# A change to a kernel

A Trainium2 kernel in raw Bass. Each change is traced through the code before it is run; then its result is given, and at the end why.

## The inputs

From the reference program:

~~~python
kernel_name = 'mk_gnn_resnorm_d2_gnn_r8_156d92'
~~~

The reference program's inputs, by name, type and shape:

~~~text
x: float32 [6250, 128]
src: int32 [106250]
dst: int32 [106250]
L0_gnn_W_in: float32 [128, 256]
L0_gnn_b_in: float32 [256]
L0_gnn_router_W: float32 [3, 512, 8]
L0_gnn_router_b: float32 [3, 8]
L0_gnn_weak_W: float32 [3, 4, 256, 256]
L0_gnn_weak_b: float32 [3, 4, 256]
L0_gnn_strong_W1: float32 [3, 4, 256, 512]
L0_gnn_strong_b1: float32 [3, 4, 512]
L0_gnn_strong_W2: float32 [3, 4, 512, 256]
L0_gnn_strong_b2: float32 [3, 4, 256]
L0_gnn_conf_W: float32 [3, 256, 1]
L0_gnn_conf_b: float32 [3, 1]
L0_gnn_W_out: float32 [256, 128]
L0_gnn_b_out: float32 [128]
L1_gnn_W1: float32 [128, 128]
L1_gnn_a_src1: float32 [4, 32]
L1_gnn_a_dst1: float32 [4, 32]
L1_gnn_b1: float32 [128]
L1_gnn_W2: float32 [128, 128]
L1_gnn_a_src2: float32 [1, 128]
L1_gnn_a_dst2: float32 [1, 128]
L1_gnn_b2: float32 [128]
~~~

## The kernel

This version passes the check below. Parts that the changes do not touch are left out, as marked.

~~~python
import concourse.bass as bass
from concourse import mybir
from contextlib import ExitStack
F32 = mybir.dt.float32
BF16 = mybir.dt.bfloat16
I32 = mybir.dt.int32
U32 = mybir.dt.uint32
ALU = mybir.AluOpType
ACT = mybir.ActivationFunctionType
AX = mybir.AxisListType
P = 128
N = 6250
E = 106250
GROUPS = -(-N // P)
NP = GROUPS * P
ET = 832
EP = ET * P
DUMMY = NP
IN, H, LAYERS = 128, 256, 3
LOOPS = 3750
NW, NS = 4, 4
NE = NW + NS
HEADS, HID = 4, 32
HC = HID + 1
GW = HEADS * HC + HEADS
SLOTS = 4
RING = 32
UNITS = RING // SLOTS
RUN = 64
COLS = GROUPS * RUN + RUN
UMAX = (E + GROUPS * 2 * SLOTS + RING) // SLOTS
CAP = UMAX * SLOTS + RUN
STRIDE = 22
HIST = 8
LOWEST = -1.5e38
DUMMY_SCORE = -1.0e38
EPS_LN = 1e-5
EPS_GAT = 1e-16
def w(eng, sem, value):
    if not (isinstance(value, int) and value <= 0):
        eng.wait_ge(sem, value)
def gnn_kernel(nc, x, src, dst, W_in, b_in, router_W, router_b, weak_W, weak_b, strong_W1, strong_b1,
               strong_W2, strong_b2, conf_W, conf_b, W_out, b_out, W1, a_src1, a_dst1, b1, W2, a_src2,
               a_dst2, b2, out):
    ctx = ExitStack()
    with ctx:
        def sb(name, shape, dt=F32):
            return ctx.enter_context(nc.sbuf_tensor(name, shape, dt))
        def sem(name):
            return ctx.enter_context(nc.semaphore(name))
        def dram(name, shape, dt=F32):
            return nc.dram_tensor(name, shape, dt, kind="Internal").ap()
# ... lines 53 to 56 left out
        PART_ROWS = (0, 32, 64)
        h_res = sb("h_res", [P, GROUPS, H])
        x_res = sb("x_res", [P, GROUPS, IN])
# ... lines 60 to 68 left out
        run_raw = wbuf[:, 0:GROUPS * RUN].bitcast(I32).rearrange("p (g k) -> p g k", k=RUN)
        slots_sb = wbuf[:, GROUPS * RUN:GROUPS * RUN + COLS].bitcast(I32)
# ... lines 71 to 109 left out
        cum_at = sb("cum_at", [1, GROUPS + 2], I32)
# ... lines 111 to 135 left out
        part = sb("part", [P, H])
        strong = [sb(f"strong{i}", [P, NS, 4, P]) for i in range(2)]
        weak = sb("weak", [P, NW, H])
        room = [t[:].rearrange("p s c n -> p (s c n)") for t in strong]
# ... lines 140 to 145 left out
        logit = sb("logit", [P, NE + 1])
        top = sb("top", [P, 8])
        top_at = sb("top_at", [P, 8], U32)
        top_f = sb("top_f", [P, 2])
        ex_in = sb("ex_in", [P, 2])
        ex = sb("ex", [P, 2])
        gate_n = sb("gate_n", [P, 4])
        gate_ab = sb("gate_ab", [P, 2, NE])
        gates = sb("gates", [P, NE])
        gates_t = [sb(f"gates_t{i}", [NE, P]) for i in range(2)]
        x1 = [sb(f"x1_{i}", [P, IN]) for i in range(2)]
        x1_t = [sb(f"x1_t{i}", [P, IN]) for i in range(2)]
        ln_st = sb("ln_st", [P, 6])
        ln_of = sb("ln_of", [P, 2])
        ln_mv = sb("ln_mv", [P, GROUPS, 2])
        ln_r = sb("ln_r", [P, 3, GROUPS])
        ad_cur = sb("ad_cur", [P, HEADS])
        score = sb("score", [P, SLOTS + 1, HEADS])
        m_new = sb("m_new", [P, HEADS])
        shifted = sb("shifted", [P, SLOTS + 1, HEADS])
        gacc = sb("gacc", [P, HEADS, HC])
        rden = sb("rden", [P, HEADS])
        def bank(name):
            return ctx.enter_context(nc.psum_tensor(name, [P, 512], F32))
        ps_w1 = [bank("ps_w1a"), bank("ps_w1b")]
        ps_weak = [bank("ps_weak_a"), bank("ps_weak_b")]
        ps_gate = bank("ps_gate")
        ps_moe = bank("ps_moe")
        ps_tr = bank("ps_tr")
        ps_sum = bank("ps_sum")
        acc = ps_sum[:, 0:H]
        s_const, s_ints, s_par, s_xin, s_dummy, s_wts = (sem(n) for n in (
            "s_const", "s_ints", "s_par", "s_xin", "s_dummy", "s_wts"))
        s_keys, s_1h, s_1h_used, s_hist, s_tot, s_pre, s_off, s_offT = (sem(n) for n in (
            "s_keys", "s_1h", "s_1h_used", "s_hist", "s_tot", "s_pre", "s_off", "s_offT"))
        s_bkt, s_bsum, s_bscan, s_below, s_base, s_own, s_rank, s_meta, s_scat, s_perm = (sem(n) for n in (
            "s_bkt", "s_bsum", "s_bscan", "s_below", "s_base", "s_own", "s_rank", "s_meta", "s_scat", "s_perm"))
        s_runs, s_hperm, s_xperm, s_degp, s_degT, s_kmax, s_cumP, s_cum, s_slots, s_slotst, s_long, s_longrun, s_longst = (sem(n) for n in (
            "s_runs", "s_hperm", "s_xperm", "s_degp", "s_degT", "s_kmax", "s_cumP", "s_cum", "s_slots",
            "s_slotst", "s_long", "s_longrun", "s_longst"))
        s_xc, s_xT, s_xTs, s_h0, s_h0s, s_h0st, s_prep, s_prepP = (sem(n) for n in (
            "s_xc", "s_xT", "s_xTs", "s_h0", "s_h0s", "s_h0st", "s_prep", "s_prepP"))
        gathered = [sem(f"gathered{u}") for u in range(UNITS)]
        staged = [sem(f"staged{h}") for h in range(2)]
        half_begun, arrived, round_gathered, ring_free, table_done = (sem(n) for n in (
            "half_begun", "arrived", "round_gathered", "ring_free", "table_done"))
        hcur_ready, agg_ready, opT_ready, opT_copied = sem("hcur_ready"), sem("agg_ready"), sem("opT_ready"), sem("opT_copied")
        logits_ready, logits_copied, top_ready, exp_ready, gates_ready = (sem(n) for n in (
            "logits_ready", "logits_copied", "top_ready", "exp_ready", "gates_ready"))
        w1_ready, relu_ready, gated, w2_ready = sem("w1_ready"), sem("relu_ready"), sem("gated"), sem("w2_ready")
        weak_ready, weak_copied, weak_added = sem("weak_ready"), sem("weak_copied"), sem("weak_added")
        bcast_ready, gatesT_ready, gatesT_copied, h_done = sem("bcast_ready"), sem("gatesT_ready"), sem("gatesT_copied"), sem("h_done")
        hout_ready, houtT_ready, houtT_copied, b_out_ready, z_ready, var_ready, rstd_ready = (sem(n) for n in (
            "hout_ready", "houtT_ready", "houtT_copied", "b_out_ready", "z_ready", "var_ready", "rstd_ready"))
        x1_ready, x1T_ready, x1T_copied, ones_set, row_ready, row_done = (sem(n) for n in (
            "x1_ready", "x1T_ready", "x1T_copied", "ones_set", "row_ready", "row_done"))
        shift_ready, p_ready, neg_ready, nexp_ready, z_done = (sem(n) for n in (
            "shift_ready", "p_ready", "neg_ready", "nexp_ready", "z_done"))
        s_out = sem("s_out")
        block = ctx.enter_context(nc.Block())
        n_par = [0]
        def units_of(eng, g):
            return (eng.value_load(cum[0:1, bass.ds(g, 1)], min_val=0, max_val=UMAX),
                    eng.value_load(cum[0:1, bass.ds(g + 1, 1)], min_val=2, max_val=UMAX))
        def all_units(eng):
            return eng.value_load(cum[0:1, GROUPS:GROUPS + 1], min_val=UNITS, max_val=UMAX)
        WT_DMAS = 2 * 2 + 4 + 1
        PAR_DMAS = 5 + 3 + 4 * LAYERS + 2 * (2 + 2 * HEADS)
        @block.sync
        def _(sp):
            sp.dma_start(dst_i[:], dst.rearrange("(p t) -> p t", p=P)).then_inc(s_ints, 16)
            sp.dma_start(x_res[:], x.rearrange("(g p) n -> p g n", p=P)).then_inc(s_xin, 16)
            sp.wait_ge(s_prep, 1)
            def par(o, i):
                sp.dma_start(o, i).then_inc(s_par, 16)
                n_par[0] += 1
# ... lines 222 to 255 left out
            sp.dma_start(perm[:], meta_tab.rearrange("(p g) c -> p g c", p=P)).then_inc(s_perm, 16)
            sp.wait_ge(s_slots, 1)
            sp.dma_start(slot_tab[:, 0:COLS], slots_sb).then_inc(s_slotst, 16)
            sp.wait_ge(s_long, 1)
            total = all_units(sp)
            bodies = total // UNITS
# ... lines 262 to 286 left out
        def _(pool):
# ... lines 288 to 328 left out
            for g in range(GROUPS):
                pool.indirect_dma_start(out=run_raw[:, g, :], out_offset=None, in_=src.rearrange("(a e) -> a e", a=1),
                                        in_offset=bass.IndirectOffsetOnAxis(ap=perm[:, g, 1:2], axis=1))\
                    .then_inc(gathered[UNITS - 1] if g < SLOTS else s_runs, 16)
            pool.wait_ge(s_h0st, 16 * GROUPS)
            for g in range(GROUPS):
                pool.indirect_dma_start(out=h_res[:, g, :], out_offset=None, in_=hidden_tab[0],
                                        in_offset=bass.IndirectOffsetOnAxis(ap=perm[:, g, 0:1], axis=0)).then_inc(s_hperm, 16)
            pool.wait_ge(s_slotst, 16)
            pool.wait_ge(s_cum, 1)
            most = pool.value_load(cum[0:1, GROUPS + 1:GROUPS + 2], min_val=1, max_val=E)
            with pool.If(most > RUN // SLOTS):
                with pool.Fori(0, GROUPS) as g:
# ... lines 342 to 345 left out
                    with pool.Fori(c0, c1) as c:
# ... lines 347 to 351 left out
                        pool.indirect_dma_start(out=long_raw[:], out_offset=None, in_=src.rearrange("(a e) -> a e", a=1),
                                                in_offset=bass.IndirectOffsetOnAxis(ap=long_idx[:, 0:1], axis=1)).then_inc(s_longrun, 16)
                        pool.wait_ge(s_longrun, c * 16 + 16)
                        nc.gpsimd.tensor_tensor(long_raw[:], long_raw[:], long_dummy[:], ALU.subtract)
                        pool.drain()
# ... lines 357 to 362 left out
                        pool.drain()
                        pool.dma_start(slot_tab[:, bass.ds(c * SLOTS, SLOTS)], long_raw[:]).then_inc(s_longst, 16)
                        nc.gpsimd.tensor_scalar(long_off[:, 0:1], long_off[:, 0:1], float(SLOTS), None, ALU.add)
                        nc.gpsimd.tensor_scalar(long_off[:, 1:2], long_off[:, 1:2], float(-SLOTS), None, ALU.add)
                        pool.wait_ge(s_longst, c * 16 + 16)
            pool.drain().then_inc(s_long, 1)
            pool.wait_ge(s_dummy, 16 * (LAYERS + 4))
            total = all_units(pool)
            bodies = total // UNITS
            for r in range(LAYERS + 2):
# ... lines 373 to 389 left out
                if r == LAYERS - 1:
                    for g in range(GROUPS):
                        pool.indirect_dma_start(out=x_res[:, g, :], out_offset=None, in_=x,
                                                in_offset=bass.IndirectOffsetOnAxis(ap=perm[:, g, 0:1], axis=0)).then_inc(s_xperm, 16)
                for g in range(GROUPS):
                    ids = bass.IndirectOffsetOnAxis(ap=perm[:, g, 0:1], axis=0)
                    if r < LAYERS - 1:
                        pool.wait_ge(h_done, r * GROUPS + g + 1)
                        pool.indirect_dma_start(out=hidden_tab[r + 1], out_offset=ids, in_=h_res[:, g, :], in_offset=None)\
                            .then_inc(table_done, 16)
# ... lines 400 to 410 left out
        def _(dve):
# ... lines 412 to 490 left out
            nc.vector.tensor_copy(deg_p[:], perm[:, :, 2])
            dve.drain().then_inc(s_degp, 1)
            nc.vector.tensor_copy(loop_cap[:], perm[:, :, 0])
            dve.drain()
# ... lines 495 to 499 left out
            nc.vector.reciprocal(rdeg[:], rdeg[:])
            dve.wait_ge(s_degT, 1)
            nc.vector.tensor_reduce(kmax[:], ps_tr[0:GROUPS, 256:384], AX.X, ALU.max)
            dve.drain()
# ... lines 504 to 507 left out
            nc.vector.tensor_copy(kmax[:], kmax_i[:])
            dve.drain().then_inc(s_kmax, 1)
            dve.wait_ge(s_cumP, 1)
            nc.vector.tensor_copy(cum_f[:, 0:GROUPS + 1], ps_sum[0:1, 128:128 + GROUPS + 1])
            nc.vector.tensor_reduce(cum_f[:, GROUPS + 1:GROUPS + 2], ps_sum[0:1, 256:256 + GROUPS], AX.X, ALU.max)
            dve.drain()
            nc.vector.tensor_copy(cum[:], cum_f[:])
            nc.vector.tensor_scalar(cum_at[:], cum_f[:], float(SLOTS), float(COLS - RUN), ALU.mult, ALU.min)
            dve.drain()
            nc.vector.tensor_scalar(cum[:, GROUPS:GROUPS + 1], cum_f[:, GROUPS:GROUPS + 1], float(UNITS - 1), None, ALU.add)
            dve.drain()
            nc.vector.tensor_scalar(cum[:, GROUPS:GROUPS + 1], cum[:, GROUPS:GROUPS + 1], UNITS.bit_length() - 1,
                                    UNITS.bit_length() - 1, ALU.logical_shift_right, ALU.logical_shift_left)
            dve.drain().then_inc(s_cum, 1)
            dve.wait_ge(s_h0s, GROUPS)
            nc.vector.tensor_tensor(run_m.rearrange("p (g k) -> p g k", k=RUN), iota[:, 0:RUN].unsqueeze(1).to_broadcast([P, GROUPS, RUN]),
                                    deg_p[:].unsqueeze(2).to_broadcast([P, GROUPS, RUN]), ALU.is_lt)
            dve.wait_ge(gathered[UNITS - 1], 16 * SLOTS)
            dve.wait_ge(s_runs, 16 * (GROUPS - SLOTS))
            nc.vector.tensor_scalar(run_f, run_raw.rearrange("p g k -> p (g k)"), float(-DUMMY), None, ALU.add)
            dve.drain()
            nc.vector.tensor_tensor(run_f, run_f, run_m, ALU.mult)
            dve.drain()
            nc.vector.tensor_scalar(run_raw.rearrange("p g k -> p (g k)"), run_f, float(DUMMY), None, ALU.add)
            with dve.Fori(0, GROUPS) as g:
                at = dve.value_load(cum_at[0:1, bass.ds(g, 1)], min_val=0, max_val=COLS - RUN)
                dve.drain()
                nc.vector.tensor_copy(slots_sb[:, bass.ds(at, RUN)], run_raw[:, bass.ds(g, 1), :].rearrange("p a k -> p (a k)"))
            dve.drain().then_inc(s_slots, 1)
            total = all_units(dve)
            def aggregate(r, g):
                n = g + r * GROUPS
                c0, c1 = units_of(dve, g)
                dve.drain()
                nc.vector.memset(acc, 0.0)
                with dve.Fori(total * r + c0, total * r + c1) as q:
                    dve.drain()
                    dve.wait_ge(arrived, q + (r + 2))
                    nc.vector.tensor_reduce(part[:], ring[:, bass.ds((q % UNITS) * SLOTS, SLOTS), :].rearrange("p s n -> p n s"),
                                            AX.X, ALU.add).then_inc(ring_free, 1)
                    dve.drain()
                    nc.vector.tensor_tensor(acc, acc, part[:], ALU.add)
                dve.drain()
                w(dve, opT_ready, n)
                nc.vector.tensor_scalar(agg[:], acc, rdeg[:, bass.ds(g, 1)], None, ALU.mult).then_inc(agg_ready, 1)
            def gate_experts(r, g, odd):
                n = g + r * GROUPS
                dve.wait_ge(bcast_ready, n + 1)
                for s in range(NS):
                    dve.wait_ge(relu_ready, n * NS + (s + 1))
                    nc.vector.tensor_tensor(strong[odd][:, s, :, :], strong[odd][:, s, :, :],
                                            ps_gate[:, s * P:(s + 1) * P].unsqueeze(1).to_broadcast([P, 4, P]), ALU.mult).then_inc(gated, 1)
                dve.wait_ge(weak_copied, n + 1)
                nc.vector.tensor_reduce(part[:], weak[:].rearrange("p e n -> p n e"), AX.X, ALU.add).then_inc(weak_added, 1)
                dve.drain()
                hg = h_res[:, bass.ds(g, 1), :].rearrange("p a n -> p (a n)")
                nc.vector.tensor_tensor(hg, hg, part[:], ALU.add)
            def add_strong(r, g):
                dve.drain()
                dve.wait_ge(w2_ready, g + (r * GROUPS + 1))
                hg = h_res[:, bass.ds(g, 1), :].rearrange("p a n -> p (a n)")
                nc.vector.tensor_tensor(hg, hg, ps_moe[:, 0:H], ALU.add).then_inc(h_done, 1)
            def choose(r, g):
                n = g + r * GROUPS
                dve.wait_ge(logits_copied, n + 1)
                nc.vector.tensor_scalar(ex_in[:, 1:2], logit[:, NE:NE + 1], -1.0, None, ALU.mult)
                nc.vector.max(top[:], logit[:, 0:NE])
                dve.drain()
                nc.vector.max_index(top_at[:], top[:], logit[:, 0:NE])
                nc.vector.tensor_tensor(ex_in[:, 0:1], top[:, 1:2], top[:, 0:1], ALU.subtract)
                dve.drain().then_inc(top_ready, 1)
                nc.vector.tensor_copy(top_f[:], top_at[:, 0:2])
                dve.drain()
                dve.wait_ge(exp_ready, n + 1)
                nc.vector.tensor_scalar(gate_n[:, 0:2], ex[:], 1.0, None, ALU.add)
                dve.drain()
                nc.vector.reciprocal(gate_n[:, 0:2], gate_n[:, 0:2])
                dve.drain()
                nc.vector.tensor_tensor(gate_n[:, 2:3], gate_n[:, 0:1], gate_n[:, 1:2], ALU.mult)
                dve.drain()
                nc.vector.tensor_tensor(gate_n[:, 3:4], gate_n[:, 2:3], ex[:, 0:1], ALU.mult)
                dve.drain()
                for k in range(2):
                    nc.vector.tensor_scalar(gate_ab[:, k, :], iota[:, 0:NE], top_f[:, k:k + 1], gate_n[:, 2 + k:3 + k], ALU.is_equal, ALU.mult)
                dve.drain()
                nc.vector.tensor_tensor(gates[:], gate_ab[:, 0, :], gate_ab[:, 1, :], ALU.add).then_inc(gates_ready, 1)
            dve.wait_ge(s_hperm, 16 * GROUPS)
            for r in range(LAYERS):
                def step(g, odd):
                    aggregate(r, g)
                    add_strong(r, g - 3)
                    gate_experts(r, g - 2, odd)
                    choose(r, g - 1)
                aggregate(r, 0)
                aggregate(r, 1)
                choose(r, 0)
                aggregate(r, 2)
                gate_experts(r, 0, 0)
                choose(r, 1)
                with dve.Fori(0, (GROUPS - 3) // 2) as i:
                    step(i * 2 + 3, 1)
                    step(i * 2 + 4, 0)
                add_strong(r, GROUPS - 3)
                gate_experts(r, GROUPS - 2, 1)
                choose(r, GROUPS - 1)
                gate_experts(r, GROUPS - 1, 0)
                add_strong(r, GROUPS - 2)
                add_strong(r, GROUPS - 1)
            def moments(g):
                dve.drain()
                nc.vector.bn_stats(ln_st[:], x_res[:, bass.ds(g, 1), :].rearrange("p a n -> p (a n)"))
                dve.drain()
                nc.vector.bn_aggr(ln_of[:], ln_st[:])
                dve.drain()
                nc.vector.tensor_copy(ln_mv[:, bass.ds(g, 1), :].rearrange("p a n -> p (a n)"), ln_of[:])
            def all_rstd(count):
                dve.drain()
                nc.vector.tensor_scalar(ln_r[:, 0, :], ln_mv[:, :, 1], EPS_LN, None, ALU.add).then_inc(var_ready, 1)
                dve.wait_ge(rstd_ready, count)
            nc.vector.memset(gat_rows, 1.0).then_inc(ones_set, 1)
            dve.wait_ge(s_xperm, 16 * GROUPS)
            def residual(g, odd):
                xg = x_res[:, bass.ds(g, 1), :].rearrange("p a n -> p (a n)")
                dve.wait_ge(b_out_ready, g + 1)
                nc.vector.tensor_tensor(xg, ps_weak[odd][:, 0:IN], xg, ALU.add).then_inc(z_ready, 1)
                moments(g)
            with dve.Fori(0, GROUPS // 2) as i:
                residual(i * 2, 0)
                residual(i * 2 + 1, 1)
            residual(GROUPS - 1, 0)
            all_rstd(1)
            def normalize(g, odd):
                xg = x_res[:, bass.ds(g, 1), :].rearrange("p a n -> p (a n)")
                return nc.vector.tensor_scalar(xg, xg, ln_mv[:, bass.ds(g, 1), 0:1].rearrange("p a n -> p (a n)"),
                                               ln_r[:, 2, bass.ds(g, 1)], ALU.subtract, ALU.mult)
            def x1_row(g, odd, before):
                if before:
                    dve.wait_ge(x1T_ready, g - 1)
                normalize(g, odd)
                dve.drain()
                nc.vector.tensor_copy(x1[odd][:], x_res[:, bass.ds(g, 1), :].rearrange("p a n -> p (a n)")).then_inc(x1_ready, 1)
            x1_row(0, 0, False)
            x1_row(1, 1, False)
            with dve.Fori(1, GROUPS // 2) as i:
                x1_row(i * 2, 0, True)
                x1_row(i * 2 + 1, 1, True)
            x1_row(GROUPS - 1, 0, True)
            for k in range(2):
                r = LAYERS + k
                def rows_of(unit):
                    return ring[:, bass.ds(unit % UNITS * SLOTS, SLOTS), 0:GW]
                def score_unit(q):
                    dve.wait_ge(arrived, total * LAYERS + q + (r + 2))
                    nc.vector.tensor_tensor(score[:, 0:SLOTS, :], rows_of(q)[:, :, GW - HEADS:GW],
                                            ad_cur[:].unsqueeze(1).to_broadcast([P, SLOTS, HEADS]), ALU.add)
                def leaky():
                    nc.vector.scalar_tensor_tensor(score[:, 0:SLOTS, :], score[:, 0:SLOTS, :], 0.2, score[:, 0:SLOTS, :], ALU.mult, ALU.max)
                def highest():
                    nc.vector.tensor_reduce(m_new[:], score[:].rearrange("p s h -> p h s"), AX.X, ALU.max)
                def shift():
                    nc.vector.tensor_tensor(shifted[:], score[:], m_new[:].unsqueeze(1).to_broadcast([P, SLOTS + 1, HEADS]), ALU.subtract)
                    dve.drain().then_inc(shift_ready, 1)
                    nc.vector.tensor_copy(score[:, SLOTS, :], m_new[:])
                def weigh(count, unit):
                    p = ps_gate[:, 0:(SLOTS + 1) * HEADS].rearrange("p (s h) -> p s h", h=HEADS)
                    dve.wait_ge(p_ready, count)
                    nc.vector.tensor_tensor(terms[:, SLOTS, :, :], gacc[:], p[:, SLOTS, :].unsqueeze(2).to_broadcast([P, HEADS, HC]), ALU.mult)
                    nc.vector.tensor_tensor(terms[:, 0:SLOTS, :, :], rows_of(unit)[:, :, 0:HEADS * HC].rearrange("p s (h c) -> p s h c", c=HC),
                                            p[:, 0:SLOTS, :].unsqueeze(3).to_broadcast([P, SLOTS, HEADS, HC]), ALU.mult).then_inc(ring_free, 1)
                def add_up():
                    nc.vector.tensor_reduce(gacc[:].rearrange("p h c -> p (h c)"), terms[:].rearrange("p s h c -> p (h c) s"), AX.X, ALU.add)
# ... lines 679 to 745 left out
            all_rstd(2)
            with dve.Fori(0, GROUPS) as g:
                normalize(g, 0).then_inc(z_done, 1)
        @block.scalar
        def _(act):
            act.wait_ge(s_prepP, 1)
            nc.scalar.activation(b1_t[:], ps_weak[0][:, 0:LAYERS * NS * 4], ACT.Copy)
            act.drain().then_inc(s_prepP, 1)
            for k in range(2):
                act.wait_ge(s_prepP, 3 + 4 * k)
                nc.scalar.activation(gat_wt[:], ps_weak[0][:, 128:256], ACT.Copy)
                act.drain().then_inc(s_prepP, 1)
                act.wait_ge(s_prepP, 5 + 4 * k)
                nc.scalar.activation(gat_w[k][:, P:P + 2 * HEADS], ps_weak[1][:, 0:2 * HEADS], ACT.Copy)
                act.drain().then_inc(s_prepP, 1)
            act.wait_ge(s_xin, 16)
            with act.Fori(0, GROUPS) as g:
                nc.scalar.activation(x1[0][:], x_res[:, bass.ds(g, 1), :].rearrange("p a n -> p (a n)"), ACT.Copy).then_inc(s_xc, 1)
                act.wait_ge(s_xT, g + 1)
                nc.scalar.activation(x1_t[0][:], ps_w1[0][:, 0:P], ACT.Copy).then_inc(s_xTs, 1)
                act.wait_ge(s_h0, g + 1)
                nc.scalar.activation(h_res[:, bass.ds(g, 1), :].rearrange("p a n -> p (a n)"), ps_w1[1][:, 0:H], ACT.Copy).then_inc(s_h0s, 1)
            def operands(r, g, odd):
                n = g + r * GROUPS
                if r == 0:
                    act.wait_ge(s_hperm, 16 * GROUPS)
                else:
                    act.wait_ge(h_done, g + ((r - 1) * GROUPS + 1))
                w(act, opT_ready, n)
                nc.scalar.activation(h_cur[0][:], h_res[:, bass.ds(g, 1), :].rearrange("p a n -> p (a n)"), ACT.Copy).then_inc(hcur_ready, 1)
                act.wait_ge(opT_ready, n + 1)
                w(act, logits_ready, n)
                nc.scalar.activation(h_t[0][:], ps_tr[:, 0:H], ACT.Copy)
                w(act, weak_ready, n - 1)
                nc.scalar.activation(agg_t[odd][:], ps_tr[:, H:2 * H], ACT.Copy).then_inc(opT_copied, 1)
            def logits(r, g):
                act.wait_ge(logits_ready, g + (r * GROUPS + 1))
                nc.scalar.activation(logit[:], ps_moe[:, H:H + NE + 1], ACT.Copy).then_inc(logits_copied, 1)
            def gate_exp(r, g):
                act.wait_ge(top_ready, g + (r * GROUPS + 1))
                nc.scalar.activation(ex[:], ex_in[:], ACT.Exp).then_inc(exp_ready, 1)
            def relu(r, g, odd, experts):
                n = g + r * GROUPS
                w(act, w2_ready, n - 1)
                for s in experts:
                    act.wait_ge(w1_ready, n * NS + (s + 1))
                    for c in range(4):
                        j = (r * NS + s) * 4 + c
                        last = nc.scalar.activation(strong[odd][:, s, c, :], ps_w1[s % 2][:, c * P:(c + 1) * P], ACT.Relu, bias=b1_t[:, j:j + 1])
                    last.then_inc(relu_ready, 1)
            def weak_relu(r, g, odd):
                n = g + r * GROUPS
                act.wait_ge(gatesT_ready, n + 1)
                w(act, w2_ready, n - 1)
                nc.scalar.activation(gates_t[odd][:], ps_moe[0:NE, 384:512], ACT.Copy).then_inc(gatesT_copied, 1)
                act.wait_ge(weak_ready, n + 1)
                act.wait_ge(gates_ready, n + 1)
                w(act, weak_added, n)
                for e in range(NW):
                    last = nc.scalar.activation(weak[:, e, :], ps_weak[e // 2][:, (e % 2) * H:(e % 2 + 1) * H], ACT.Relu, scale=gates[:, e:e + 1])
                last.then_inc(weak_copied, 1)
            for r in range(LAYERS):
                def step(g, odd):
                    operands(r, g, odd)
                    relu(r, g - 1, 1 - odd, (0, 1))
                    gate_exp(r, g - 1)
                    logits(r, g)
                    relu(r, g - 1, 1 - odd, (2, 3))
                    weak_relu(r, g - 1, 1 - odd)
                operands(r, 0, 0)
                logits(r, 0)
                relu(r, 0, 0, range(NS))
                operands(r, 1, 1)
                gate_exp(r, 0)
                logits(r, 1)
                weak_relu(r, 0, 0)
                step(2, 0)
                with act.Fori(0, (GROUPS - 3) // 2) as i:
                    step(i * 2 + 3, 1)
                    step(i * 2 + 4, 0)
                gate_exp(r, GROUPS - 1)
                relu(r, GROUPS - 1, 0, range(NS))
                weak_relu(r, GROUPS - 1, 0)
            def state(g, odd, before):
                act.wait_ge(h_done, g + (LAYERS - 1) * GROUPS + 1)
                if before:
                    act.wait_ge(houtT_ready, g - 1)
                nc.scalar.activation(h_cur[odd][:], h_res[:, bass.ds(g, 1), :].rearrange("p a n -> p (a n)"), ACT.Copy).then_inc(hout_ready, 1)
            def state_t(g, odd):
                act.wait_ge(houtT_ready, g + 1)
                nc.scalar.activation(h_t[odd][:], ps_w1[odd][:, 0:H], ACT.Copy).then_inc(houtT_copied, 1)
            state(0, 0, False)
            state(1, 1, False)
            state_t(0, 0)
            with act.Fori(1, GROUPS // 2) as i:
                state(i * 2, 0, True)
                state_t(i * 2 - 1, 1)
# ... lines 843 to 846 left out
            state_t(GROUPS - 1, 0)
            def all_rstd(count):
                act.wait_ge(var_ready, count)
                nc.scalar.activation(ln_r[:, 1, :], ln_r[:, 0, :], ACT.Ln)
                act.drain()
                nc.scalar.activation(ln_r[:, 2, :], ln_r[:, 1, :], ACT.Exp, scale=-0.5).then_inc(rstd_ready, 1)
            all_rstd(1)
            def table_operand(k, g, odd):
                act.wait_ge(x1T_ready, g + (k * GROUPS + 1))
                nc.scalar.activation(x1_t[odd][:], ps_w1[odd][:, 0:P], ACT.Copy).then_inc(x1T_copied, 1)
            def table_row(k, g, odd):
                act.wait_ge(row_ready, g + (k * GROUPS + 1))
                row = gat_rows[:, bass.ds(g, 1), :].rearrange("p a n -> p (a n)")
                nc.scalar.activation(row[:, 0:HEADS * HC].rearrange("p (h c) -> p h c", c=HC)[:, :, 0:HID],
                                     ps_weak[odd][:, 0:P].rearrange("p (h c) -> p h c", c=HID), ACT.Copy)
                nc.scalar.activation(row[:, GW - HEADS:GW], ps_weak[odd][:, P:P + HEADS], ACT.Copy)
                nc.scalar.activation(ad[k][:, bass.ds(g, 1), :].rearrange("p a n -> p (a n)"), ps_weak[odd][:, P + HEADS:P + 2 * HEADS], ACT.Copy)
                act.drain().then_inc(row_done, 1)
# ... lines 865 to 873 left out
            def weights(k, g):
                c0, c1 = units_of(act, g)
                with act.Fori(total * k + c0, total * k + c1) as q:
                    act.wait_ge(shift_ready, q + 1)
                    nc.scalar.activation(ps_gate[:, 0:(SLOTS + 1) * HEADS], shifted[:].rearrange("p s h -> p (s h)"), ACT.Exp).then_inc(p_ready, 1)
            def elu_exp(g):
                act.wait_ge(neg_ready, g + 1)
                nc.scalar.activation(y_exp[:], y_neg[:], ACT.Exp).then_inc(nexp_ready, 1)
# ... lines 882 to 899 left out
        def _(pe):
            mm = nc.tensor.matmul
            pe.wait_ge(s_const, 1)
            pe.wait_ge(s_par, 16 * PAR_DMAS)
            nc.tensor.transpose(ps_weak[0][:, 0:LAYERS * NS * 4], b1_rows[:], ident[0:LAYERS * NS * 4, 0:LAYERS * NS * 4]).then_inc(s_prepP, 1)
            for k in range(2):
                pe.wait_ge(s_prepP, 2 + 4 * k)
                nc.tensor.transpose(ps_weak[0][:, 128:256], gat_w[k][:, 0:P], ident[:]).then_inc(s_prepP, 1)
                pe.wait_ge(s_prepP, 4 + 4 * k)
                mm(ps_weak[1][:, 0:2 * HEADS], gat_wt[:], gat_a[k][:], start=True, stop=True).then_inc(s_prepP, 1)
            pe.wait_ge(s_prepP, 10)
            def count(i, half):
                pe.wait_ge(s_1h, i * 2 + (half + 1))
                for t in range(HIST):
                    last = mm(ps_sum[0:GROUPS, 0:P], hi1h[:, half, t, :], lo1h[:, half, t, :], start=False, stop=False)
                last.then_inc(s_1h_used, 1)
# ... lines 916 to 941 left out
            for g in range(GROUPS):
# ... lines 943 to 945 left out
                mm(own, tri_b[:], bucket1h[:, g, :], start=False, stop=True).then_inc(s_own, 1)
            pe.wait_ge(s_degp, 1)
            nc.tensor.transpose(ps_tr[0:GROUPS, 256:384], deg_p[:], ident[:]).then_inc(s_degT, 1)
            pe.wait_ge(s_kmax, 1)
            mm(ps_sum[0:1, 128:128 + GROUPS + 1], kmax[:], tri[0:GROUPS, 0:GROUPS + 1], start=True, stop=True)
            nc.tensor.transpose(ps_sum[0:1, 256:256 + GROUPS], kmax[:], ident[0:GROUPS, 0:GROUPS]).then_inc(s_cumP, 1)
            def operands(r, g):
                n = g + r * GROUPS
                pe.wait_ge(hcur_ready, n + 1)
                w(pe, opT_copied, n)
                nc.tensor.transpose(ps_tr[:, 0:P], h_cur[0][:, 0:P], ident[:])
                nc.tensor.transpose(ps_tr[:, P:H], h_cur[0][:, P:H], ident[:])
                pe.wait_ge(agg_ready, n + 1)
                nc.tensor.transpose(ps_tr[:, H:H + P], agg[:, 0:P], ident[:])
                nc.tensor.transpose(ps_tr[:, H + P:2 * H], agg[:, P:H], ident[:]).then_inc(opT_ready, 1)
            def router(r, g, odd):
                n = g + r * GROUPS
                w(pe, h_done, n - 2)
                w(pe, gatesT_copied, n - 1)
                pe.wait_ge(opT_copied, n + 1)
                lg = ps_moe[:, H:H + NE + 1]
                mm(lg, ones_row[:], rt_b[:, r, :], start=True, stop=False)
                for k in range(2):
                    mm(lg, h_t[0][:, k * P:(k + 1) * P], rt_w[:, r, k, :], start=False, stop=False)
                for k in range(2):
                    last = mm(lg, agg_t[odd][:, k * P:(k + 1) * P], rt_w[:, r, 2 + k, :], start=False, stop=k == 1)
                last.then_inc(logits_ready, 1)
            def strong_first(r, g, odd, experts):
                n = g + r * GROUPS
                for s in experts:
                    w(pe, relu_ready, n * NS + (s - 1))
                    for c in range(4):
                        for k in range(2):
                            last = mm(ps_w1[s % 2][:, c * P:(c + 1) * P], w1_w[:, k, s, c * P:(c + 1) * P],
                                      agg_t[odd][:, k * P:(k + 1) * P], start=k == 0, stop=k == 1)
                    last.then_inc(w1_ready, 1)
            def gates_transposed(r, g, more):
                n = g + r * GROUPS
                pe.wait_ge(gates_ready, n + 1)
                if more:
                    pe.wait_ge(logits_copied, n + 2)
                nc.tensor.transpose(ps_moe[0:NE, 384:512], gates[:], ident[:]).then_inc(gatesT_ready, 1)
            def weak_experts(r, g, odd):
                n = g + r * GROUPS
                w(pe, weak_copied, n)
                for j in range(2):
                    mm(ps_weak[j][:], ones_b[:], wk_parts[:, r, j * 512:(j + 1) * 512], start=True, stop=False)
                    for k in range(2):
                        last = mm(ps_weak[j][:], agg_t[odd][:, k * P:(k + 1) * P], wk_w[:, k, j * 512:(j + 1) * 512], start=False, stop=k == 1)
                last.then_inc(weak_ready, 1)
            def broadcast(r, g):
                n = g + r * GROUPS
                w(pe, gated, n * NS)
                for s in range(NS):
                    last = mm(ps_gate[:, s * P:(s + 1) * P], gates[:, NW + s:NW + s + 1].to_broadcast([P, P]), ident[:], start=True, stop=True)
                last.then_inc(bcast_ready, 1)
            def second(r, g, odd, more):
                n = g + r * GROUPS
                pe.wait_ge(gatesT_copied, n + (2 if more else 1))
                w(pe, h_done, n)
                mm(ps_moe[:, 0:H], gates_t[odd][:], b2_w[:], start=True, stop=False)
                for s in range(NS):
                    pe.wait_ge(gated, n * NS + (s + 1))
                    for c in range(4):
                        last = mm(ps_moe[:, 0:H], strong[odd][:, s, c, :], w2_w[:, c, s, :], start=False, stop=s == NS - 1 and c == 3)
                last.then_inc(w2_ready, 1)
            for r in range(LAYERS):
                def step(g, odd):
                    operands(r, g)
                    strong_first(r, g - 1, 1 - odd, (0, 1))
                    router(r, g, odd)
                    strong_first(r, g - 1, 1 - odd, (2, 3))
                    gates_transposed(r, g - 1, True)
                    weak_experts(r, g - 1, 1 - odd)
                    second(r, g - 2, odd, True)
                    broadcast(r, g - 1)
                pe.wait_ge(s_wts, 16 * WT_DMAS * (r + 1))
                operands(r, 0)
                router(r, 0, 0)
                strong_first(r, 0, 0, range(NS))
                weak_experts(r, 0, 0)
                operands(r, 1)
                router(r, 1, 1)
                gates_transposed(r, 0, True)
                broadcast(r, 0)
                step(2, 0)
                with pe.Fori(0, (GROUPS - 3) // 2) as i:
                    step(i * 2 + 3, 1)
                    step(i * 2 + 4, 0)
                strong_first(r, GROUPS - 1, 0, range(NS))
                gates_transposed(r, GROUPS - 1, False)
                weak_experts(r, GROUPS - 1, 0)
                broadcast(r, GROUPS - 1)
                second(r, GROUPS - 2, 1, True)
                second(r, GROUPS - 1, 0, False)
            def state_t(g, odd, before):
                pe.wait_ge(hout_ready, g + 1)
                if before:
                    pe.wait_ge(houtT_copied, g - 1)
                nc.tensor.transpose(ps_w1[odd][:, 0:P], h_cur[odd][:, 0:P], ident[:])
                nc.tensor.transpose(ps_w1[odd][:, P:H], h_cur[odd][:, P:H], ident[:]).then_inc(houtT_ready, 1)
            def project(g, odd, before):
                if before:
                    pe.wait_ge(z_ready, g - 1)
                mm(ps_weak[odd][:, 0:IN], ones_row[:], b_out_r[:], start=True, stop=False)
                pe.wait_ge(houtT_copied, g + 1)
                for k in range(2):
                    last = mm(ps_weak[odd][:, 0:IN], h_t[odd][:, k * P:(k + 1) * P], w_out[:, k, :], start=False, stop=k == 1)
                last.then_inc(b_out_ready, 1)
            state_t(0, 0, False)
            state_t(1, 1, False)
            project(0, 0, False)
            state_t(2, 0, True)
            project(1, 1, False)
            with pe.Fori(1, GROUPS // 2) as i:
                state_t(i * 2 + 1, 1, True)
                project(i * 2, 0, True)
# ... lines 1063 to 1065 left out
            def table_operand(k, g, odd, before):
                n = g + k * GROUPS
                pe.wait_ge(x1_ready, n + 1)
                if before:
                    pe.wait_ge(x1T_copied, n + 1 - before)
                nc.tensor.transpose(ps_w1[odd][:, 0:P], x1[odd][:], ident[:]).then_inc(x1T_ready, 1)
            def table_row(k, g, odd, before):
                n = g + k * GROUPS
                pe.wait_ge(x1T_copied, n + 1)
                if before:
                    pe.wait_ge(row_done, n + 1 - before)
                mm(ps_weak[odd][:, 0:P + 2 * HEADS], x1_t[odd][:], gat_w[k][:], start=True, stop=True).then_inc(row_ready, 1)
            pe.wait_ge(z_ready, GROUPS)
            table_operand(0, 0, 0, 0)
            table_operand(0, 1, 1, 0)
# ... lines 1081 to 1092 left out
_INS = ['x', 'src', 'dst', 'L0_gnn_W_in', 'L0_gnn_b_in', 'L0_gnn_router_W', 'L0_gnn_router_b', 'L0_gnn_weak_W', 'L0_gnn_weak_b',
# ... lines 1094 to 1096 left out
def kernel(**inputs):
# ... lines 1098 to 1102 left out
    for name in _INS:
# ... lines 1104 to 1111 left out
        args.append(nc.dram_tensor(f"in_{name}", a.shape, mybir.dt.from_np(a.dtype), kind="ExternalInput").ap())
    args.append(nc.dram_tensor("out", (NP, IN), F32, kind="ExternalOutput").ap())
# ... lines 1114 to 1117 left out
~~~

## The check

Each version is built for the chip and then run in the instruction-level simulator with its race detector on. The run must end, and the outputs must be finite and agree with the reference within bounds. A version can fail by a data race, a semaphore race, a deadlock, NaN or inf, wrong values, a read of memory that it has not written, or a refusal by the build. The simulator fills memory that was never written with NaN and refuses most reads of bytes that still belong to an earlier tile. The race detector takes semaphore waits and drains, with what follows from them, as order. Queue order serves between TensorE's matmuls and transposes, except in the row-tile case below; on another engine it does not order a compute instruction's write after an earlier compute instruction's read, whatever the distance. It also counts as data races, when nothing orders them, two engines on one PSUM bank and 32-partition quadrant, reads included; two matmuls from different row tiles of one tiling mode into one bank and quadrant; and two Pool instructions in which different Q7 cores both read or both write the same 16 partitions, the cores being counted from each operand's start partition. A wait on an engine's compute instruction covers its earlier compute instructions. Most reads of SBUF or PSUM bytes last written under another tensor's name are refused, padding included.

## Change 1, to the kernel above

~~~diff
--- before.py
+++ after.py
@@ -155,8 +155,8 @@
         gates_t = [sb(f"gates_t{i}", [NE, P]) for i in range(2)]
         x1 = [sb(f"x1_{i}", [P, IN]) for i in range(2)]
         x1_t = [sb(f"x1_t{i}", [P, IN]) for i in range(2)]
-        ln_st = sb("ln_st", [P, 6])
-        ln_of = sb("ln_of", [P, 2])
+        ln_st = sb("ln_st", [P, 2, 6])
+        ln_of = sb("ln_of", [P, 2, 2])
         ln_mv = sb("ln_mv", [P, GROUPS, 2])
         ln_r = sb("ln_r", [P, 3, GROUPS])
         ad_cur = sb("ad_cur", [P, HEADS])
@@ -180,8 +180,8 @@
             "s_keys", "s_1h", "s_1h_used", "s_hist", "s_tot", "s_pre", "s_off", "s_offT"))
         s_bkt, s_bsum, s_bscan, s_below, s_base, s_own, s_rank, s_meta, s_scat, s_perm = (sem(n) for n in (
             "s_bkt", "s_bsum", "s_bscan", "s_below", "s_base", "s_own", "s_rank", "s_meta", "s_scat", "s_perm"))
-        s_runs, s_hperm, s_xperm, s_degp, s_degT, s_kmax, s_cumP, s_cum, s_slots, s_slotst, s_long, s_longrun, s_longst = (sem(n) for n in (
-            "s_runs", "s_hperm", "s_xperm", "s_degp", "s_degT", "s_kmax", "s_cumP", "s_cum", "s_slots",
+        s_runs, s_hperm, s_xperm, s_degp, s_degT, s_kmax, s_cumP, s_cum, s_compact, s_slots, s_slotst, s_long, s_longrun, s_longst = (sem(n) for n in (
+            "s_runs", "s_hperm", "s_xperm", "s_degp", "s_degT", "s_kmax", "s_cumP", "s_cum", "s_compact", "s_slots",
             "s_slotst", "s_long", "s_longrun", "s_longst"))
         s_xc, s_xT, s_xTs, s_h0, s_h0s, s_h0st, s_prep, s_prepP = (sem(n) for n in (
             "s_xc", "s_xT", "s_xTs", "s_h0", "s_h0s", "s_h0st", "s_prep", "s_prepP"))
@@ -529,10 +529,15 @@
             nc.vector.tensor_tensor(run_f, run_f, run_m, ALU.mult)
             dve.drain()
             nc.vector.tensor_scalar(run_raw.rearrange("p g k -> p (g k)"), run_f, float(DUMMY), None, ALU.add)
-            with dve.Fori(0, GROUPS) as g:
+            dve.drain().then_inc(s_compact, 1)
+            def compact(g):
                 at = dve.value_load(cum_at[0:1, bass.ds(g, 1)], min_val=0, max_val=COLS - RUN)
-                dve.drain()
-                nc.vector.tensor_copy(slots_sb[:, bass.ds(at, RUN)], run_raw[:, bass.ds(g, 1), :].rearrange("p a k -> p (a k)"))
+                dve.wait_ge(s_compact, g + 1)
+                nc.vector.tensor_scalar(slots_sb[:, bass.ds(at, RUN)], run_raw[:, bass.ds(g, 1), :].rearrange("p a k -> p (a k)"),
+                                        0.0, None, ALU.add).then_inc(s_compact, 1)
+            with dve.Fori(0, GROUPS // 2) as i:
+                compact(i * 2)
+            compact(GROUPS - 1)
             dve.drain().then_inc(s_slots, 1)
             total = all_units(dve)
             def aggregate(r, g):
@@ -595,9 +600,9 @@
             for r in range(LAYERS):
                 def step(g, odd):
                     aggregate(r, g)
-                    add_strong(r, g - 3)
                     gate_experts(r, g - 2, odd)
                     choose(r, g - 1)
+                    add_strong(r, g - 3)
                 aggregate(r, 0)
                 aggregate(r, 1)
                 choose(r, 0)
@@ -607,34 +612,41 @@
                 with dve.Fori(0, (GROUPS - 3) // 2) as i:
                     step(i * 2 + 3, 1)
                     step(i * 2 + 4, 0)
-                add_strong(r, GROUPS - 3)
                 gate_experts(r, GROUPS - 2, 1)
                 choose(r, GROUPS - 1)
+                add_strong(r, GROUPS - 3)
                 gate_experts(r, GROUPS - 1, 0)
                 add_strong(r, GROUPS - 2)
                 add_strong(r, GROUPS - 1)
             def moments(g):
                 dve.drain()
-                nc.vector.bn_stats(ln_st[:], x_res[:, bass.ds(g, 1), :].rearrange("p a n -> p (a n)"))
-                dve.drain()
-                nc.vector.bn_aggr(ln_of[:], ln_st[:])
-                dve.drain()
-                nc.vector.tensor_copy(ln_mv[:, bass.ds(g, 1), :].rearrange("p a n -> p (a n)"), ln_of[:])
+                nc.vector.bn_stats(ln_st[:, 0, :], x_res[:, bass.ds(g, 1), :].rearrange("p a n -> p (a n)"))
+                dve.drain()
+                nc.vector.bn_aggr(ln_of[:, 0, :], ln_st[:, 0, :])
+                dve.drain()
+                nc.vector.tensor_copy(ln_mv[:, bass.ds(g, 1), :].rearrange("p a n -> p (a n)"), ln_of[:, 0, :])
             def all_rstd(count):
                 dve.drain()
                 nc.vector.tensor_scalar(ln_r[:, 0, :], ln_mv[:, :, 1], EPS_LN, None, ALU.add).then_inc(var_ready, 1)
                 dve.wait_ge(rstd_ready, count)
             nc.vector.memset(gat_rows, 1.0).then_inc(ones_set, 1)
             dve.wait_ge(s_xperm, 16 * GROUPS)
-            def residual(g, odd):
-                xg = x_res[:, bass.ds(g, 1), :].rearrange("p a n -> p (a n)")
-                dve.wait_ge(b_out_ready, g + 1)
-                nc.vector.tensor_tensor(xg, ps_weak[odd][:, 0:IN], xg, ALU.add).then_inc(z_ready, 1)
-                moments(g)
+            def residual(g, count):
+                for k in range(count):
+                    dve.wait_ge(b_out_ready, g + (k + 1))
+                    xg = x_res[:, bass.ds(g + k, 1), :].rearrange("p a n -> p (a n)")
+                    nc.vector.tensor_tensor(xg, ps_weak[k][:, 0:IN], xg, ALU.add).then_inc(z_ready, 1)
+                dve.drain()
+                for k in range(count):
+                    nc.vector.bn_stats(ln_st[:, k, :], x_res[:, bass.ds(g + k, 1), :].rearrange("p a n -> p (a n)"))
+                dve.drain()
+                for k in range(count):
+                    nc.vector.bn_aggr(ln_of[:, k, :], ln_st[:, k, :])
+                dve.drain()
+                nc.vector.tensor_copy(ln_mv[:, bass.ds(g, count), :], ln_of[:, 0:count, :])
             with dve.Fori(0, GROUPS // 2) as i:
-                residual(i * 2, 0)
-                residual(i * 2 + 1, 1)
-            residual(GROUPS - 1, 0)
+                residual(i * 2, 2)
+            residual(GROUPS - 1, 1)
             all_rstd(1)
             def normalize(g, odd):
                 xg = x_res[:, bass.ds(g, 1), :].rearrange("p a n -> p (a n)")
@@ -765,6 +777,12 @@
                 nc.scalar.activation(x1_t[0][:], ps_w1[0][:, 0:P], ACT.Copy).then_inc(s_xTs, 1)
                 act.wait_ge(s_h0, g + 1)
                 nc.scalar.activation(h_res[:, bass.ds(g, 1), :].rearrange("p a n -> p (a n)"), ps_w1[1][:, 0:H], ACT.Copy).then_inc(s_h0s, 1)
+            act.wait_ge(s_cum, 1)
+            with act.Fori(0, GROUPS // 2) as i:
+                at = act.value_load(cum_at[0:1, bass.ds(i * 2 + 1, 1)], min_val=0, max_val=COLS - RUN)
+                act.wait_ge(s_compact, i * 2 + 2)
+                nc.scalar.activation(slots_sb[:, bass.ds(at, RUN)], run_raw[:, bass.ds(i * 2 + 1, 1), :].rearrange("p a k -> p (a k)"),
+                                     ACT.Copy).then_inc(s_compact, 1)
             def operands(r, g, odd):
                 n = g + r * GROUPS
                 if r == 0:
@@ -809,8 +827,8 @@
                     operands(r, g, odd)
                     relu(r, g - 1, 1 - odd, (0, 1))
                     gate_exp(r, g - 1)
+                    relu(r, g - 1, 1 - odd, (2, 3))
                     logits(r, g)
-                    relu(r, g - 1, 1 - odd, (2, 3))
                     weak_relu(r, g - 1, 1 - odd)
                 operands(r, 0, 0)
                 logits(r, 0)
@@ -819,7 +837,11 @@
                 gate_exp(r, 0)
                 logits(r, 1)
                 weak_relu(r, 0, 0)
-                step(2, 0)
+                relu(r, 1, 1, range(NS))
+                operands(r, 2, 0)
+                gate_exp(r, 1)
+                logits(r, 2)
+                weak_relu(r, 1, 1)
                 with act.Fori(0, (GROUPS - 3) // 2) as i:
                     step(i * 2 + 3, 1)
                     step(i * 2 + 4, 0)
@@ -1012,13 +1034,12 @@
             for r in range(LAYERS):
                 def step(g, odd):
                     operands(r, g)
-                    strong_first(r, g - 1, 1 - odd, (0, 1))
+                    strong_first(r, g - 1, 1 - odd, range(NS))
                     router(r, g, odd)
-                    strong_first(r, g - 1, 1 - odd, (2, 3))
+                    broadcast(r, g - 1)
                     gates_transposed(r, g - 1, True)
                     weak_experts(r, g - 1, 1 - odd)
                     second(r, g - 2, odd, True)
-                    broadcast(r, g - 1)
                 pe.wait_ge(s_wts, 16 * WT_DMAS * (r + 1))
                 operands(r, 0)
                 router(r, 0, 0)
@@ -1026,16 +1047,22 @@
                 weak_experts(r, 0, 0)
                 operands(r, 1)
                 router(r, 1, 1)
+                broadcast(r, 0)
                 gates_transposed(r, 0, True)
-                broadcast(r, 0)
-                step(2, 0)
+                strong_first(r, 1, 1, range(NS))
+                operands(r, 2)
+                router(r, 2, 0)
+                broadcast(r, 1)
+                gates_transposed(r, 1, True)
+                weak_experts(r, 1, 1)
+                second(r, 0, 0, True)
                 with pe.Fori(0, (GROUPS - 3) // 2) as i:
                     step(i * 2 + 3, 1)
                     step(i * 2 + 4, 0)
                 strong_first(r, GROUPS - 1, 0, range(NS))
+                broadcast(r, GROUPS - 1)
                 gates_transposed(r, GROUPS - 1, False)
                 weak_experts(r, GROUPS - 1, 0)
-                broadcast(r, GROUPS - 1)
                 second(r, GROUPS - 2, 1, True)
                 second(r, GROUPS - 1, 0, False)
             def state_t(g, odd, before):
~~~

### Trace

Step 1. The hunks in order.
- `ln_st` becomes [P,2,6] and `ln_of` becomes [P,2,2].
- A new semaphore `s_compact` is added.
- The slot compaction is split. DVE takes even g and the last, ACT takes odd g. It touches `cum_at`, `run_raw` and `slots_sb`.
- DVE `step` and its epilogue move `add_strong(g-3)` behind `choose(g-1)`. This touches `h_res`, `ps_moe` and `h_done`.
- `moments` uses row 0. `residual` works on pairs through `ps_weak[0]` and `ps_weak[1]`.
- ACT gains the odd compaction loop, after the h0 loop.
- ACT `step` puts `relu (2,3)` before `logits`. The peeled turn for g=2 has its own order.
- PE `step` runs all of `strong_first` before `router`, and `broadcast` moves ahead of `gates_transposed`. Prologue and epilogue change likewise. This touches `ps_w1`, `ps_gate`, `ps_moe` and `gates`.

Step 2. Do the `s_compact` counts meet? GROUPS = 49.
- DVE's drain gives 1. `compact(0)` waits 1 and gives 2. ACT i=0 waits 2 and gives 3. `compact(2)` waits 3 and gives 4.
- In a middle trip, i=12, `compact(24)` waits 25 and gives 26, and ACT waits 26 and gives 27.
- Last, `compact(46)` waits 47 and gives 48, ACT g=47 waits 48 and gives 49, and `compact(48)` waits 49.
One increment is possible at each value, so neither ambiguity nor a cycle arises. The overlapping 64-wide writes into `slots_sb` follow the chain. The final drain and `s_slots` follow a wait on 49, which covers ACT's last write.

Step 3. Are the operands of the new ACT copy ready and legal? `act.wait_ge(s_cum, 1)` follows DVE's `cum_at` write and a drain. `run_raw` is finished by the drain that gives `s_compact` its first 1. The int32 values are small (at most 6272), so the fp32 path is exact, and adding 0.0 is exact too. DVE needs `s_h0s` at 49 before this point, and ACT gives all of those in the preceding loop. No cycle there.

Step 4. Does the moved `add_strong` upset `ps_moe`? At turn g, `router` waits `h_done` at n-2, which is `add_strong(g-3)`. DVE reaches that after `choose(g-1)`, which needs `exp_ready`. ACT gives it in `gate_exp(g-1)`, after `relu (0,1)` and before `logits(g)`. PE has issued `strong_first(g-1)` ahead of `router(g)`, so its expert 2 waits only on relu 0 and expert 3 on relu 1. For g=3, r=0: `router` waits 1, `add_strong(0)` waits `w2_ready` 1, and `second(0)` ran in the peeled turn. No cycle appears.

Step 5. Do ACT and DVE read the `ps_moe` bank together? `add_strong(g-3)` waits for `second(g-3)`, which waits `gatesT_copied` for g-2. PE's `gates_transposed(g-2)` had waited `logits_copied` for g-1. ACT's next reads there follow `router(g)`, which waits for that `add_strong`. The line `w(pe, h_done, n - 2)` closes the bank question.

Step 6. `broadcast` reads `gates` as the moving-through operand `gates[:, NW + s:NW + s + 1].to_broadcast([P, P])`. Its only wait is `w(pe, gated, n * NS)`. The wait `pe.wait_ge(gates_ready, n + 1)` sits in `gates_transposed`, which used to come first and now comes after. What orders `gates(g-1)` before `broadcast(g-1)` in the loop? `router(g)` waits `h_done` at n-2, given by `add_strong(g-3)`, which in DVE's new order follows `choose(g-1)` and a drain. With g=3, `h_done` 1 comes behind `choose(2)`, so `broadcast(2)` is covered. In the middle, g=25, `h_done` 23 is behind `choose(24)`. In the steady loop the order holds.

Step 7. The same question for the prologue, r=0. PE runs `operands(0)`, `router(0)`, `strong_first(0)`, `weak_experts(0)`, `operands(1)`, `router(1)`, `broadcast(0)`.
- `operands(1)` waits `hcur_ready` 2 and `agg_ready` 2. DVE's order is `aggregate(0)`, `aggregate(1)`, `choose(0)`, so `agg_ready` 2 comes before the write of `gates`.
- `router(1)` waits `opT_copied` 2. Its `h_done` value is -1 and its `gatesT_copied` value is 0, both skipped by `w`.
- ACT gives `opT_copied` 2 in `operands(1)`, ahead of `gate_exp(0)`, which `choose(0)` still needs.
- `broadcast(0)` asks for `gated` at 0, which is skipped.
No wait that PE has passed follows `nc.vector.tensor_tensor(gates[:], gate_ab[:, 0, :], gate_ab[:, 1, :], ALU.add).then_inc(gates_ready, 1)`. PE's read and DVE's write of `gates` are unordered. Timing also favours the read: DVE still has the exp wait, a reciprocal and several drains to go.

Step 8. `broadcast(1)` follows `router(2)`. That waits `h_done` 0, skipped, and `gatesT_copied` 1, which follows `gates(0)` only. `broadcast(1)` waits `gated` 4, reached in `gate_experts(0)`, before `choose(1)` in DVE's order. `gates(1)` is unordered as well. In the epilogue, `broadcast(48)` waits `gated` 192, from `gate_experts(47)`, again before `choose(48)`. `strong_first(48)` waits only on relus, which need no `gates`. The last `router` covered `gates(47)` only. At r=1, `broadcast(0)` waits `gated` 196, from the previous layer, so the gap repeats.

Step 9. Does the opposite direction hold, a write of new `gates` over an old read? DVE passes `bcast_ready` for g-2 in `gate_experts(g-2)` before `choose(g-1)`, and the `logits_copied` chain covers the earlier reads. The fault is the read ahead of the write.

Step 10. `residual(g, 2)`: `b_out_ready` g+1 then g+2, banks `ps_weak[0]` and `ps_weak[1]`. PE's `project(2)` waits `z_ready` 1, given by the first add. `project(1)` needs no later `z_ready`. Drains part the add, `bn_stats`, `bn_aggr` and the copy, and the next pair's drains part the copy's read of `ln_of` from its rewrite. The shapes [P,2,2] agree. For the last, count=1 uses g=48 and `ps_weak[0]`. This closes.

Step 11. Weighing. The compaction chain, the moved `add_strong` and the pairs hold. The unguarded `broadcast` of groups 0, 1 and 48 is a PE read and a DVE write of `gates` with no order on any schedule. In layer 0 the first read may also meet bytes not yet written, so NaN or an unwritten read is a possible other face. The certain fault is the missing order, and a data race is forecast.

Verdict before the run: it fails with a data race (chance of passing: 4 in 100).

### Result

The version read memory that it had not written, or went out of bounds.

~~~text
RuntimeError: Attempt to read data for sbuf tensor gates (id: 89) accessed memory that's uninitialized
~~~

## Trying a fix

Step 7: the message's unwritten `gates` is what `broadcast(0)` reads; step 8 has groups 1 and 48. One `gates_ready` wait inside `broadcast` serves all. Likewise, epilogue `gates_transposed(48)` lost its order after the moved `add_strong(46)` on bank `ps_moe`; it needs `h_done` at n - 1.

~~~diff
--- before.py
+++ after.py
@@ -1007,4 +1007,6 @@
                 if more:
                     pe.wait_ge(logits_copied, n + 2)
+                else:
+                    pe.wait_ge(h_done, n - 1)
                 nc.tensor.transpose(ps_moe[0:NE, 384:512], gates[:], ident[:]).then_inc(gatesT_ready, 1)
             def weak_experts(r, g, odd):
@@ -1019,4 +1021,5 @@
                 n = g + r * GROUPS
                 w(pe, gated, n * NS)
+                pe.wait_ge(gates_ready, n + 1)
                 for s in range(NS):
                     last = mm(ps_gate[:, s * P:(s + 1) * P], gates[:, NW + s:NW + s + 1].to_broadcast([P, P]), ident[:], start=True, stop=True)
~~~

Every `broadcast` now follows its `choose`, whose `exp_ready` comes from `gate_exp` before any later PE work is needed. At the epilogue `h_done` n - 1 is 47 in layer 0, given by `add_strong(46)`, which needs only `second(46)` and `choose(48)`, so no cycle closes. The first stop hid later phases, so a fault in the paired `residual` or in left-out lines could still show; a pass is likely. Chance of passing: 87 in 100.

The patched version passed the check.

The pass confirms that both waits together clear the failing read and close no cycle; the patched version was not run on a chip. The patch cures the fault and keeps every move of the change. The `gates_ready` wait left in `gates_transposed` is now redundant, as `broadcast` of the same group runs first. The `h_done` hunk was not tested alone, and no run showed its race. It holds that transpose, and the TensorE work queued behind it, until `add_strong` of group 46 is done.

## Why change 1 failed

The deciding rule: a read on one engine has to be ordered after the write on another that it needs, by a wait on the producer's semaphore or by a wait on something that follows the write. Before the change `gates_transposed` ran first and its wait covered `broadcast` too.

The epilogue's rule is the skill's PSUM page: TensorE writing and VectorE reading one bank and quadrant at once is a collision.

A chip would be harmed: the architecture page calls unsynced concurrent access to the same memory a real hazard.

The trace in hindsight. Step 7 found the missing order but step 11 ranked its outcome wrongly. It called the unwritten read "a possible other face" and chose the race. Step 7 had itself recorded that DVE still had the exp wait, a reciprocal and several drains to go. Nothing printed writes `gates` before `choose(0, 0)`, so the first bad read meets unwritten bytes, which the check refuses.

Step 5 closed the `ps_moe` bank for the loop only. In the epilogue `choose(r, GROUPS - 1)` now precedes `add_strong(r, GROUPS - 3)`, so the `gates_ready` wait of the last `gates_transposed` no longer covers that read. The DVE read and the PE transpose share partitions 0 to 31 of one bank, the transpose in its first 8 partitions. The failing run stopped before this place. Step 11's statement that the moved `add_strong` holds is therefore false.

Two smaller statements are also wrong. Step 6 calls `gates` the moving-through operand; it is the second argument of `mm`, the stationary one. Step 9 reaches a true conclusion but credits the `logits_copied` chain: `choose(g-1)` waits for the logits of g-1, whose `router` runs before `gates_transposed(g-2)`. The cover is `dve.wait_ge(weak_copied, n + 1)` in `gate_experts(g-2)`, since ACT's `weak_relu` waits for `gatesT_ready` first.

To carry over. When a read is moved ahead of the wait that ordered it after its producer, check the peeled turns before and after the loop as well as the loop; if the tensor has no earlier writer and the timing favours the read, forecast an unwritten read. When work is moved behind a semaphore's increment, recheck each wait that used that semaphore to cover it, epilogue included.
